# Two-layer fusion transformer with patch embedding, attention and routed expert layers

A Trainium2 kernel in raw Bass, and a series of changes to it. Each change is traced through the code, then its result is given.

The kernel embeds image patches by matrix products, joins them with text rows in `h`, and runs two attention layers over 16 samples of 68 tokens. After the first layer a top-2 router sorts tokens into 128-row expert blocks; after the second, a code selects one of eight small experts. Each engine has its own instruction stream: the sync queue loads weights, the tensor engine writes products into eight PSUM banks, the scalar and vector engines evacuate and transform them, and gpsimd does fills, elementwise work and row fetches. The attention and block loops are software pipelines in which one step works on several samples or blocks at different stages. All order between engines comes from counting semaphores such as `filled`, `patch_ps`, `qk_ps` and `xg_ps`, which only grow and are compared by `wait_ge`.

## The inputs

The reference program's inputs, by name, type and shape:

~~~text
x: float32 [16, 3, 96, 96]
txt: float32 [16, 32, 192]
L0_tok_W: float32 [192, 768]
L0_attn_norm_scale: float32 [192]
L0_attn_norm_bias: float32 [192]
L0_attn_W_attn: float32 [192, 576]
L0_attn_b_attn: float32 [576]
L0_attn_W_proj: float32 [192, 192]
L0_attn_b_proj: float32 [192]
L0_attn_sinks: float32 [12]
L0_attn_rezero: float32 [1]
L0_ffn_Wr: float32 [16, 192]
L0_ffn_W1: float32 [16, 192, 768]
L0_ffn_b1: float32 [16, 768]
L0_ffn_W2: float32 [16, 768, 192]
L0_ffn_b2: float32 [16, 192]
L1_attn_qkv_weight: float32 [576, 192]
L1_attn_qkv_bias: float32 [576]
L1_attn_proj_weight: float32 [192, 192]
L1_attn_proj_bias: float32 [192]
L1_ffn_enc_w: float32 [192, 64]
L1_ffn_enc_b: float32 [64]
L1_ffn_sw_w: float32 [64, 8]
L1_ffn_sw_b: float32 [8]
L1_ffn_w1: float32 [8, 192, 64]
L1_ffn_b1: float32 [8, 64]
L1_ffn_w2: float32 [8, 64, 192]
L1_ffn_b2: float32 [8, 192]
~~~

## The kernel

This version passes the check below. Parts that the changes do not touch are left out, as marked.

~~~python
from contextlib import ExitStack
import concourse.bass as bass
from concourse import mybir
ALU = mybir.AluOpType
ACT = mybir.ActivationFunctionType
F32 = mybir.dt.float32
BF16 = mybir.dt.bfloat16
AX_X = mybir.AxisListType.X
P = 128
B = 16
NPATCH = 36
NTXT = 32
T = NPATCH + NTXT
C = 192
C1 = C - P
HEADS = 12
HD = C // HEADS
SLOT = 32
NG = HEADS // 4
HALF = 6 * T
PF = 6
PAIR = 64 + NPATCH
E0, F0 = 16, 768
E1, R1 = 8, 64
FC = F0 // P
TOK = B * T
TOPK = 2
S = P
NBLK = (TOPK * TOK + E0 * (S - 1)) // S
NPICK = TOPK * B
MAXB = -(-TOK // S)
ROUND = 12582912.0
U32 = mybir.dt.uint32
I32 = mybir.dt.int32
RC = E1 * R1 // P
G4 = 4 * T
EPS = 1e-5
MASKED = -1.0e30
def fusion_kernel(nc, t, out):
    with ExitStack() as ctx:
        def sb(name, shape, dt=F32):
            return ctx.enter_context(nc.sbuf_tensor(name, shape, dt))
        def sem(name):
            return ctx.enter_context(nc.semaphore(name))
        bank = [ctx.enter_context(nc.psum_tensor(f"bank{i}", [P, 512], F32)) for i in range(4)]
        quad = ctx.enter_context(nc.psum_tensor("quad", [P, 4, 512], F32))
# ... lines 47 to 78 left out
        rope_a, rope_b = sb("rope_a", [T, 2 * HEADS, HD]), sb("rope_b", [T, 2 * HEADS, HD])
        qk = sb("qk", [T, 2 * HEADS, SLOT])
        qT = sb("qT", [P, NG, T])
        kT = sb("kT", [P, NG, 4, T])
# ... lines 83 to 89 left out
        XT0, XT1 = sb("XT0", [P, B * T]), sb("XT1", [C1 + 1, B * T])
        encT = sb("encT", [R1 + 1, B * T])
        lg = sb("lg", [T, B, E0])
        r1, r2, r3 = (sb(f"route{i}", [T, B, E0]) for i in range(3))
        one_hot1 = sb("one_hot1", [T, B, E1])
        oneT, oneT16 = sb("oneT", [E1, B * T]), sb("oneT16", [E1, B * T], BF16)
        sel16 = sb("sel16", [E1, RC * P], BF16)
        yT0, yT1 = sb("yT0", [P, G4]), sb("yT1", [C1, G4])
        rs = [sb(f"rs{i}", [T, B]) for i in range(4)]
        iota = sb("iota", [P, P])
        tri_in = sb("tri_in", [T, T])
        tri16, ones16 = sb("tri16", [T, T], BF16), sb("ones16", [T, T], BF16)
        tick, warm = sb("tick", [1, 1]), sb("warm", [1, 1])
        tok1, pad = sb("tok1", [T, 1]), sb("pad", [P, NBLK])
        pick = [sb(f"pick{k}", [T, B, E0]) for k in range(TOPK)]
        gates = sb("gates", [T, TOPK, B])
        picks16 = sb("picks16", [T, B, E0], BF16)
        picked = sb("picked", [T, E0])
        limits = sb("limits", [T, MAXB])
        over = sb("over", [T, E0, MAXB])
        nblk, blk_a, blk_b, first_slot = (sb(x, [T, E0]) for x in ("nblk", "blk_a", "blk_b", "first_slot"))
        place = sb("place", [T, B, E0])
        slot, blk_of, in_blk = (sb(x, [T, TOPK, B]) for x in ("slot", "blk_of", "in_blk"))
        in_hot = sb("in_hot", [T, NPICK, S], BF16)
        blk_hot = sb("blk_hot", [T, NPICK, NBLK], BF16)
# ... lines 115 to 138 left out
        patch_in = [sem(f"patch_in{i}") for i in range(B // 4)]
        tok_in, txt_in, attn_in, late_in = (sem(x) for x in ("tok_in", "txt_in", "attn_in", "late_in"))
        ln_stored, out_sent = (sem(x) for x in ("ln_stored", "out_sent"))
        picks_in = [sem(f"picks_in{i}") for i in range(B // 4)]
# ... lines 143 to 146 left out
        (pick_done, count_ps, sort_step, who_ready, rb_set, who_ps, rows_ready, idx_set, xg_ps, xs_sb, hid_ps, hid_sb,
         blk_ps, ys_done, moe_done) = (sem(x) for x in (
             "pick_done", "count_ps", "sort_step", "who_ready", "rb_set", "who_ps", "rows_ready", "idx_set", "xg_ps",
             "xs_sb", "hid_ps", "hid_sb", "blk_ps", "ys_done", "moe_done"))
        (filled, patch_ps, patch_sb, stats_done, sqrt_done, ln_step, ln_done, xn_done, xT_ps, xT_sb, v_ps, qk_ps, v_sb,
         rope_mul, qk_done, qkT_ps, q_sb, k_sb, s_ps, top_raw, top_done, s_sub, e_done, sink_done, pT_ps, pT_sb, o_ps,
         den_done, rden_done, p_done, v_set, b_added, oT_sb, y_ps, h_done) = (sem(x) for x in (
             "filled", "patch_ps", "patch_sb", "stats_done", "sqrt_done", "ln_step", "ln_done", "xn_done", "xT_ps",
             "xT_sb", "v_ps", "qk_ps", "v_sb", "rope_mul", "qk_done", "qkT_ps", "q_sb", "k_sb", "s_ps", "top_raw",
             "top_done", "s_sub", "e_done", "sink_done", "pT_ps", "pT_sb", "o_ps", "den_done", "rden_done", "p_done",
# ... lines 157 to 162 left out
        one16_done, sel_done = sem("one16_done"), sem("sel_done")
        named_done, slot_known = sem("named_done"), sem("slot_known")
        mark_sb = [sem(f"mark_sb{i}") for i in range(2)]
        ln_rows = nc.dram_tensor("ln_rows", (TOK, C), F32, kind="Internal").ap()
        y_rows = nc.dram_tensor("y_rows", (TOPK * TOK + NBLK * S, C), F32, kind="Internal").ap()
# ... lines 168 to 175 left out
        late_consts = [
            (router0[:, :], t["wrT"][0:P]), (router1[:, :], t["wrT"][P:C]),
            (iota[:, :], t["iota"].to_broadcast([P, P])),
            (tok1[:, :], t["tok1"]), (pad[:, :], t["pad"]),
            (qkv_w0[1][:, :], t["qkv1"][0:P]), (qkv_w1[1][:, :], t["qkv1"][P:C + 1]),
            (proj_w[1][:, 0, :], t["proj1"][0:P]), (proj_w[1][0:C1, 1, :], t["proj1"][P:C]), (proj_b[1][:, :], t["bproj1"].to_broadcast([T, C])),
            (enc_w0[:, :], t["encw"][0:P]), (enc_w1[:, :], t["encw"][P:C + 1]), (sw_w[:, :], t["sww"]),
            (f1_w0[:, :], t["f1w1"][0:P]), (f1_w1[:, :], t["f1w1"][P:C + 1]),
            (f1_w2[:, :, :], t["f1w2"].rearrange("(c p) n -> p c n", p=P)), (f1_b2[:, :], t["f1b2"]),
            (sel[:, :], t["sel"]),
        ]
        ATTN_IN, LATE_IN = 16 * len(attn_consts), 16 * len(late_consts)
        FILLS = 9
        def blk(m, k):
            return 2 * m + k, k % 2, m + k // 2 + 1
        def positive(x):
            return not isinstance(x, int) or x > 0
        HB, LB = B // 2, B - 4
        TURN_BANKS = [(1, 3), (4, 5)]
        def static_in(s, table):
            return isinstance(s, int) and s in table
        def keep_mark(engine, copy, i):
            engine.wait_ge(mark_ps, i + 1)
            g, c = i // RC, i % RC
            copy(marks[:, c, g * G4:(g + 1) * G4], bank[4 + i % 4][:, 0:G4]).then_inc(mark_sb[i % 2], 1)
        DEPTH = 5
        def in_flight(s, lag):
            return not isinstance(s, int) or lag <= s < B + lag
        block = ctx.enter_context(nc.Block())
        @block.sync
        def _(sp):
            sp.dma_start(w_tok[:, :, :], t["wtokT"]).then_inc(tok_in, 16)
            sp.dma_start(h[NPATCH:T, :, :], t["txt"].rearrange("b n c -> n b c")).then_inc(txt_in, 16)
            for i in range(B // 4):
                sp.dma_start(patches[:, 2 * i:2 * i + 2, :, :], t["patchT"][i]).then_inc(patch_in[i], 16)
            for dst, src in attn_consts:
                sp.dma_start(dst, src).then_inc(attn_in, 16)
            for dst, src in late_consts:
                sp.dma_start(dst, src).then_inc(late_in, 16)
            sp.wait_ge(xn_done, 2 * B)
            sp.dma_start(ln_rows.rearrange("(b t) c -> t b c", b=B), xn_all[:, :, :]).then_inc(ln_stored, 16)
            def expert_of(j):
                e = sp.value_load(expert_i[0:1, bass.ds(j, 1)], min_val=0, max_val=E0 - 1)
                return bass.ds(e, 1)
            def load_first(m, k):
                j, p, u = blk(m, k)
                e = expert_of(j)
                if positive(j - 1):
                    sp.wait_ge(hid_ps, 2 * (j - 1))
                w1 = t["w1"][e, :, :].rearrange("o k f -> (o k) f")
                sp.dma_start(w1a[p][:, :], w1[0:P]).then_inc(w1_in[p], 16)
                sp.dma_start(w1b[p][:, :], w1[P:C + 1]).then_inc(w1_in[p], 16)
            def load_second(m, k):
                j, p, u = blk(m, k)
                e = expert_of(j)
                if positive(j - 1):
                    sp.wait_ge(blk_ps, j - 1)
                    sp.wait_ge(ys_done, j - 1)
                w2 = t["w2"][e, :, :].rearrange("o p n -> (o p) n")
                sp.dma_start(w2a[p][:, :, :].rearrange("p c n -> p (c n)"), w2).then_inc(w2_in[p], 16)
                sp.dma_start(b2a[p][:, :], t["b2"][e, :].to_broadcast([P, C])).then_inc(w2_in[p], 16)
            sp.wait_ge(who_ready, 1)
            load_first(0, 0)
            load_second(0, 0)
            load_first(0, 1)
            load_second(0, 1)
            load_first(0, 2)
            load_first(0, 3)
            load_second(0, 2)
            with sp.Fori(1, NBLK // 2 - 1) as m:
                for k in range(2):
                    load_first(m, k + 2)
                    load_second(m, k + 1)
            load_second(NBLK // 2 - 1, 1)
            for p in range(2):
                sp.wait_ge(y_out[p], 16 * (NBLK // 2))
            sp.wait_ge(f_hadd, B)
            for g in range(B // 4):
                for k in range(TOPK):
                    rows = y_rows[k * TOK + g * G4:k * TOK + (g + 1) * G4].rearrange("(b t) c -> t b c", b=4)
                    sp.dma_start(yk[k][:, 4 * g:4 * g + 4, :], rows).then_inc(picks_in[g], 16)
            for g in range(B // 4):
                sp.wait_ge(yout_done, 4 * g + 4)
                sp.dma_start(out.rearrange("b n c -> n b c")[:, 4 * g:4 * g + 4, :],
                             yout[:, 4 * g:4 * g + 4, :]).then_inc(out_sent, 16)
            sp.wait_ge(out_sent, 16 * (B // 4))
        @block.gpsimd
        def _(pool):
            nc.gpsimd.memset(qk[:, :, :], 0.0).then_inc(filled, 1)
            nc.gpsimd.memset(kT[:, :, :, :], 0.0).then_inc(filled, 1)
            nc.gpsimd.memset(v_cur[:, :, :, :], 0.0).then_inc(filled, 1)
            nc.gpsimd.memset(xT1[:, :], 1.0).then_inc(filled, 1)
            nc.gpsimd.memset(XT1[:, :], 1.0).then_inc(filled, 1)
            nc.gpsimd.memset(encT[:, :], 1.0).then_inc(filled, 1)
            for p in range(2):
                nc.gpsimd.memset(xs1[p][:, :], 1.0).then_inc(filled, 1)
            nc.gpsimd.memset(ones16[:, :], 1.0).then_inc(filled, 1)
            pool.wait_ge(filled, FILLS)
            pool.wait_ge(attn_in, ATTN_IN)
            def attention(l):
                base = l * B
                def set_v(b):
                    pool.wait_ge(v_sb, base + b + 1)
                    if positive(base + b):
                        pool.wait_ge(o_ps, base + b)
                    nc.gpsimd.tensor_copy(v_cur[:, :, ::3, :],
                                          v_all[:, b, :, :].rearrange("p (a two) d -> p a two d", two=2)).then_inc(v_set, 1)
                def add_bias(b):
                    pool.wait_ge(xn_done, 2 * base + b + 1)
                    nc.gpsimd.tensor_tensor(h[:, b, :], h[:, b, :], proj_b[l][:, :], ALU.add).then_inc(b_added, 1)
                def rope_add(b):
                    pool.wait_ge(rope_mul, b + 1)
                    if positive(b):
                        pool.wait_ge(qkT_ps, b)
                    nc.gpsimd.tensor_tensor(qk[:, :, 0:HD], rope_a[:, :, :], rope_b[:, :, :],
                                            ALU.add).then_inc(qk_done, 1)
                def divide(b):
                    pool.wait_ge(rden_done, base + b + 1)
                    if positive(base + b):
                        pool.wait_ge(pT_ps, base + b)
                    nc.gpsimd.tensor_tensor(prob[:, :, :], sc[:, :, :],
                                            rden[:, :].unsqueeze(2).to_broadcast([T, HEADS, T]),
                                            ALU.mult).then_inc(p_done, 1)
                def step(s):
                    if in_flight(s, 3):
                        set_v(s - 3)
                    if in_flight(s, 0):
                        add_bias(s)
                    if l == 0 and in_flight(s, 0):
                        rope_add(s)
                    if in_flight(s, 2):
                        divide(s - 2)
                for s in range(DEPTH + 1):
                    step(s)
                with pool.Fori(DEPTH + 1, B - 1, 2) as s:
                    step(s)
                    step(s + 1)
                for s in range(B, B + DEPTH):
                    step(s)
            pool.wait_ge(rb_set, 1)
            attention(0)
            def add_ln(b):
                pool.wait_ge(xn_done, B + b + 1)
                nc.gpsimd.tensor_tensor(h[:, b, :], h[:, b, :], xn_all[:, b, :], ALU.add).then_inc(f_hadd, 1)
            with pool.Fori(0, B) as b:
                add_ln(b)
            pool.wait_ge(late_in, LATE_IN)
            nc.gpsimd.tensor_copy(sel16[:, :], sel[:, :]).then_inc(sel_done, 1)
            pool.wait_ge(slot_known, 2)
            nc.gpsimd.tensor_tensor(named[:, :, 0, :], blk_hot[:, :, :],
                                    tok1[:, 0:1].unsqueeze(2).to_broadcast([T, NPICK, NBLK]), ALU.mult).then_inc(named_done, 1)
# ... lines 327 to 329 left out
            def take_waits():
                nc.gpsimd.tensor_tensor(tick[:, :], tok1[0:1, 0:1], tok1[0:1, 0:1], ALU.add)
            def fetch(m, k, n):
# ... lines 333 to 336 left out
                pool.wait_ge(rows_ready, 1)
                nc.gpsimd.tensor_copy(idx_in[p][:, :], row_in[:, bass.ds(j, 1)]).then_inc(idx_set, 1)
                pool.wait_ge(idx_set, n)
                pool.wait_ge(ln_stored, 16)
# ... lines 341 to 343 left out
            def store(m, k, n):
# ... lines 345 to 347 left out
                pool.wait_ge(rows_ready, 1)
                nc.gpsimd.tensor_copy(idx_out[p][:, :], row_out[:, bass.ds(j, 1)]).then_inc(idx_set, 1)
                pool.wait_ge(idx_set, n)
                pool.wait_ge(ys_done, j + 1)
# ... lines 352 to 367 left out
        def _(act):
            def sqrt_var(k, lo, hi):
                act.wait_ge(ln_step, 10 * k + 5)
                nc.scalar.activation(lnv[:, 5, lo:hi], lnv[:, 4, lo:hi], ACT.Sqrt).then_inc(sqrt_done, 1)
            def attention(l, before):
                base = l * B
                def evac_qk(b):
                    act.wait_ge(qkT_ps, base + b + 1)
                    act.wait_ge(s_ps, 2 * (base + b))
                    nc.scalar.copy(qT[:, :, :], bank[3][:, 0:NG * T]).then_inc(q_sb, 1)
                    for j in range(4):
                        nc.scalar.copy(kT[SLOT * j:SLOT * j + SLOT, :, j, :],
                                       bank[3][SLOT * j:SLOT * j + SLOT, NG * T:2 * NG * T]).then_inc(k_sb, 1)
                def evac_x(b):
# ... lines 382 to 388 left out
                    else:
                        nc.scalar.copy(xT0[:, :], bank[0][:, 0:T]).then_inc(xT_sb, 1)
                        nc.scalar.copy(xT1[0:C1, :], bank[0][0:C1, T:2 * T]).then_inc(xT_sb, 1)
                def evac_p(b):
                    act.wait_ge(pT_ps, base + b + 1)
# ... lines 394 to 397 left out
                def evac_o(b):
                    act.wait_ge(o_ps, base + b + 1)
                    if positive(base + b):
                        act.wait_ge(y_ps, base + b)
                    nc.scalar.copy(oT[:, 0, :], bank[2][:, C:C + T])
                    nc.scalar.copy(oT[0:C1, 1, :], bank[2][0:C1, C + T:C + 2 * T]).then_inc(oT_sb, 1)
                def exp(b):
                    act.wait_ge(s_sub, base + b + 1)
# ... lines 406 to 409 left out
                def evac_v(b):
                    act.wait_ge(v_ps, base + b + 1)
                    nc.scalar.copy(v_all[:, b, :, 0:HD],
                                   bank[2][0:T, 0:C].rearrange("p (h d) -> p h d", d=HD)).then_inc(v_sb, 1)
                def step(s):
                    if static_in(s, before):
                        before[s]()
                    if in_flight(s, 4):
                        evac_p(s - 4)
                    if in_flight(s, 0):
                        evac_x(s)
                    if in_flight(s, 4):
                        evac_o(s - 4)
                    if in_flight(s, 1):
                        evac_qk(s - 1)
                    if in_flight(s, 2):
                        exp(s - 2)
                    if in_flight(s, 0):
                        evac_v(s)
# ... lines 429 to 433 left out
                for s in range(B, B + DEPTH):
                    step(s)
            def keep_rows(l, g):
                a, c = TURN_BANKS[g % 2]
                act.wait_ge(f_xT_ps, 4 * l + g + 1)
                nc.scalar.copy(XT0[:, g * G4:(g + 1) * G4], bank[a][:, 0:G4]).then_inc(f_xT_sb, 1)
                nc.scalar.copy(XT1[0:C1, g * G4:(g + 1) * G4], bank[c][0:C1, 0:G4]).then_inc(f_xT_sb, 1)
            act.wait_ge(filled, FILLS)
            nc.scalar.activation(warm[:, :], ones16[0:1, 0:1], ACT.Sqrt)
            sqrt_var(0, 0, HB)
            act.wait_ge(attn_in, ATTN_IN)
            attention(0, {2: lambda: sqrt_var(1, HB, B), B + 2: lambda: sqrt_var(2, 0, LB),
                          B + 4: lambda: (keep_rows(0, 0), keep_rows(0, 1))})
            sqrt_var(3, LB, B)
            keep_rows(0, 2)
            keep_rows(0, 3)
            act.wait_ge(f_route, 2)
            nc.scalar.activation(r1[:, :, :], r1[:, :, :], ACT.Exp).then_inc(f_exp, 1)
            def keep_block(m, k):
                j, p, u = blk(m, k)
                act.wait_ge(xg_ps, j + 1)
                if positive(j - 1):
                    act.wait_ge(hid_ps, 2 * (j - 1))
                nc.scalar.copy(xs0[p][:, :], bank[0][:, 0:S]).then_inc(xs_sb, 1)
                nc.scalar.copy(xs1[p][0:C1, :], bank[0][0:C1, S:2 * S]).then_inc(xs_sb, 1)
            def gelu_block(m, k):
                j, p, u = blk(m, k)
                if positive(j - 1):
                    act.wait_ge(blk_ps, j - 1)
                act.wait_ge(hid_ps, 2 * j + 1)
                nc.scalar.activation(hb[p][:, 0:4, :].rearrange("p c s -> p (c s)"), bank[1 + 2 * p][:, 0:4 * S],
                                     ACT.Gelu).then_inc(hid_sb, 1)
                act.wait_ge(hid_ps, 2 * j + 2)
                nc.scalar.activation(hb[p][:, 4:6, :].rearrange("p c s -> p (c s)"), bank[2 + 2 * p][:, 0:2 * S],
                                     ACT.Gelu).then_inc(hid_sb, 1)
            keep_block(0, 0)
            keep_block(0, 1)
            gelu_block(0, 0)
            for k in range(1, 3):
                keep_block(0, k + 1)
                gelu_block(0, k)
            with act.Fori(1, NBLK // 2 - 1) as m:
                for k in range(1, 3):
                    keep_block(m, k + 1)
                    gelu_block(m, k)
            gelu_block(NBLK // 2 - 1, 1)
            sqrt_var(4, 0, 4)
            attention(1, {2: lambda: sqrt_var(5, 4, HB), 5: lambda: sqrt_var(6, HB, B),
                          B + 2: lambda: sqrt_var(7, 0, LB), B + 4: lambda: (keep_rows(1, 0), keep_rows(1, 1))})
            sqrt_var(8, LB, B)
            def keep_code(g):
                act.wait_ge(f_enc_ps, g + 1)
                nc.scalar.copy(encT[0:R1, g * G4:(g + 1) * G4], bank[6 + g % 2][0:R1, 0:G4]).then_inc(f_enc_sb, 1)
            keep_code(0)
            keep_code(1)
            keep_rows(1, 2)
            keep_rows(1, 3)
            keep_code(2)
            keep_code(3)
            act.wait_ge(f_route, 9)
            nc.scalar.activation(r1[:, :, 0:E1], r1[:, :, 0:E1], ACT.Exp).then_inc(f_exp, 1)
            for g in range(B // 4):
                act.wait_ge(oneT_ps, g + 1)
                nc.scalar.copy(oneT[:, g * G4:(g + 1) * G4], bank[4 + g][0:E1, 0:G4]).then_inc(oneT_sb, 1)
            def gelus(g):
                if positive(g):
                    act.wait_ge(gm_done, RC * g)
                for c in range(RC):
                    act.wait_ge(f_hid_ps, g * RC + c + 1)
                    nc.scalar.activation(hid[:, c, :], bank[c][:, 0:G4], ACT.Gelu).then_inc(f_hid_sb, 1)
            def keep_yT(g):
                act.wait_ge(yT_ps, 2 * g + 1)
                if positive(g):
                    act.wait_ge(f_y_ps, 2 * g)
                nc.scalar.copy(yT0[:, :], bank[6][:, 0:G4]).then_inc(yT_sb, 1)
                act.wait_ge(yT_ps, 2 * g + 2)
                nc.scalar.copy(yT1[:, :], bank[7][0:C1, 0:G4]).then_inc(yT_sb, 1)
            for i in range(0, 8, 2):
                keep_mark(act, nc.scalar.copy, i)
            gelus(0)
            for i in range(8, 16, 2):
                keep_mark(act, nc.scalar.copy, i)
            for g in range(1, B // 4):
                gelus(g)
                keep_yT(g - 1)
            keep_yT(B // 4 - 1)
        @block.vector
        def _(dve):
            def row_stats(b):
                nc.vector.bn_stats(stats[:, b, :], h[:, b, :]).then_inc(stats_done, 1)
            def ln(k, phase, lo, hi):
                dve.wait_ge(stats_done, B * phase + hi)
                n = 10 * k
                add, sub, mul = ALU.add, ALU.subtract, ALU.mult
                nc.vector.tensor_tensor(lnv[:, 0, lo:hi], stats[:, lo:hi, 1], stats[:, lo:hi, 4], add).then_inc(ln_step, 1)
                nc.vector.tensor_tensor(lnv[:, 1, lo:hi], stats[:, lo:hi, 1], stats[:, lo:hi, 4], sub).then_inc(ln_step, 1)
                nc.vector.tensor_tensor(lnv[:, 3, lo:hi], stats[:, lo:hi, 2], stats[:, lo:hi, 5], add).then_inc(ln_step, 1)
                dve.wait_ge(ln_step, n + 3)
                nc.vector.scalar_tensor_tensor(lnv[:, 2, lo:hi], lnv[:, 1, lo:hi], 0.25, lnv[:, 1, lo:hi], mul, mul).then_inc(ln_step, 1)
                nc.vector.tensor_scalar(mean[:, lo:hi], lnv[:, 0, lo:hi], 0.5, None, mul).then_inc(ln_done, 1)
                nc.vector.tensor_scalar(lnv[:, 6, lo:hi], lnv[:, 3, lo:hi], 1.0 / C, EPS, mul, add).then_inc(ln_done, 1)
                dve.wait_ge(ln_done, 2 * k + 2)
                dve.wait_ge(ln_step, n + 4)
                nc.vector.tensor_tensor(lnv[:, 4, lo:hi], lnv[:, 6, lo:hi], lnv[:, 2, lo:hi], add).then_inc(ln_step, 1)
                dve.wait_ge(sqrt_done, k + 1)
                nc.vector.reciprocal(lnv[:, 0, lo:hi], lnv[:, 5, lo:hi]).then_inc(ln_step, 1)
                dve.wait_ge(ln_step, n + 6)
                nc.vector.tensor_tensor(lnv[:, 1, lo:hi], lnv[:, 4, lo:hi], lnv[:, 0, lo:hi], mul).then_inc(ln_step, 1)
                dve.wait_ge(ln_step, n + 7)
                nc.vector.tensor_tensor(lnv[:, 2, lo:hi], lnv[:, 1, lo:hi], lnv[:, 5, lo:hi], add).then_inc(ln_step, 1)
                dve.wait_ge(ln_step, n + 8)
                nc.vector.tensor_scalar(lnv[:, 3, lo:hi], lnv[:, 2, lo:hi], 0.5, None, mul).then_inc(ln_step, 1)
                dve.wait_ge(ln_step, n + 9)
                nc.vector.reciprocal(rstd[:, lo:hi], lnv[:, 3, lo:hi]).then_inc(ln_step, 1)
                dve.wait_ge(ln_step, n + 10)
            def normalise(b, n, also=None):
                if n is not None:
                    dve.wait_ge(xT_ps, n)
                nc.vector.tensor_scalar(xn[:, :], h[:, b, :], mean[:, bass.ds(b, 1)], rstd[:, bass.ds(b, 1)],
                                        ALU.subtract, ALU.mult).then_inc(xn_done, 1)
            def normalise_all(phase, lo, hi):
                for b in range(lo, hi):
                    nc.vector.tensor_scalar(xn_all[:, b, :], h[:, b, :], mean[:, b:b + 1], rstd[:, b:b + 1],
                                            ALU.subtract, ALU.mult).then_inc(xn_done, 1)
            def attention(l, after):
                base = l * B
                def row_max(b):
                    raw = quad[0:T, 0:2, 0:HALF].rearrange("p j (h k) -> p j h k", k=T)
                    by_bank = lambda x: x.rearrange("p (j h) -> p j h", j=2)
                    dve.wait_ge(s_ps, 2 * (base + b + 1))
                    nc.vector.tensor_reduce(by_bank(top[:, b, :]), raw, AX_X, ALU.max).then_inc(top_raw, 1)
# ... lines 565 to 574 left out
                def rope(b):
                    dve.wait_ge(qk_ps, base + b + 1)
                    x = bank[1][0:T, 0:2 * C].rearrange("p (h d) -> p h d", d=HD)
                    if l == 1:
                        dve.wait_ge(qkT_ps, base + b)
                        nc.vector.tensor_copy(qk[:, :, 0:HD], x).then_inc(rope_mul, 1)
                        return
                    if not isinstance(b, int) or b:
# ... lines 583 to 590 left out
                def residual(b):
                    dve.wait_ge(y_ps, base + b + 1)
                    dve.wait_ge(b_added, base + b + 1)
                    y = bank[0][0:T, 2 * T:2 * T + C]
                    if l == 0:
                        nc.vector.scalar_tensor_tensor(h[:, b, :], y, rezero[:, 0:1], h[:, b, :], ALU.mult,
                                                       ALU.add).then_inc(h_done, 1)
                    else:
                        nc.vector.tensor_tensor(h[:, b, :], y, h[:, b, :], ALU.add).then_inc(h_done, 1)
                    dve.wait_ge(h_done, base + b + 1)
                    row_stats(b)
                def row_sum(b):
                    dve.wait_ge(e_done, base + b + 1)
# ... lines 604 to 612 left out
                def step(s):
                    if in_flight(s, 2):
                        row_max(s - 2)
                    if in_flight(s, 0):
                        rope(s)
                    if in_flight(s + 1, 0):
                        normalise(s + 1, base + s + 1)
                    if in_flight(s, 2):
                        row_sum(s - 2)
                    if in_flight(s, 4):
                        residual(s - 4)
                    if static_in(s, after):
                        after[s]()
                if l:
                    normalise(0, base)
                for s in range(DEPTH):
                    step(s)
                with dve.Fori(DEPTH, B - 2, 2) as s:
                    step(s)
                    step(s + 1)
                for s in range(B - 1, B + DEPTH):
                    step(s)
            dve.wait_ge(txt_in, 16)
            for i in range(B // 2):
                dve.wait_ge(patch_ps, i + 1)
                nc.vector.tensor_copy(h[0:NPATCH, 2 * i, :], bank[i % 4][0:NPATCH, 0:C])
                nc.vector.tensor_copy(h[0:NPATCH, 2 * i + 1, :], bank[i % 4][64:64 + NPATCH, 0:C]).then_inc(patch_sb, 1)
                dve.wait_ge(patch_sb, i + 1)
                row_stats(2 * i)
                row_stats(2 * i + 1)
                if i == HB // 2:
                    ln(0, 0, 0, HB)
                    normalise(0, 0)
            dve.wait_ge(attn_in, ATTN_IN)
            dve.wait_ge(filled, FILLS)
            nc.vector.tensor_copy(ident16[:, :], ident[0:T, 0:T])
            nc.vector.tensor_copy(mask16[:, :].rearrange("p (h k) -> p h k", k=T),
                                  mask_in[:, :].unsqueeze(1).to_broadcast([T, 6, T]))
            nc.vector.tensor_copy(tri16[:, :], tri_in[:, :])
            nc.vector.tensor_scalar(proj_b[0][:, :], proj_b[0][:, :], rezero[:, 0:1], None, ALU.mult).then_inc(rb_set, 1)
            nc.vector.tensor_scalar(sinks4[:, :], sinks[:, :], 4.0, None, ALU.mult)
            def ln_early(k, phase):
                ln(k, phase, 0, LB)
                normalise_all(phase, 0, HB)
            def ln_late(k, phase):
                normalise_all(phase, HB, LB)
                ln(k, phase, LB, B)
                normalise_all(phase, LB, B)
            attention(0, {1: lambda: ln(1, 0, HB, B), B + 1: lambda: ln_early(2, 1)})
            ln_late(3, 1)
            dve.wait_ge(late_in, LATE_IN)
            dve.wait_ge(f_log_ps, B)
            bc = lambda x, n: x.unsqueeze(2).to_broadcast([T, B, n])
            logit0 = bank[2][0:T, 0:B * E0].rearrange("p (b e) -> p b e", e=E0)
            nexp = iota[0:T, 0:E0].unsqueeze(1).to_broadcast([T, B, E0])
            nc.vector.tensor_reduce(rs[0][:, :], logit0, AX_X, ALU.max).then_inc(f_route, 1)
            dve.wait_ge(f_route, 1)
            nc.vector.tensor_tensor(r1[:, :, :], logit0, bc(rs[0][:, :], E0), ALU.subtract).then_inc(f_route, 1)
            dve.wait_ge(f_exp, 1)
            nc.vector.tensor_reduce(rs[1][:, :], r1[:, :, :], AX_X, ALU.add).then_inc(f_route, 1)
            dve.wait_ge(f_route, 3)
# ... lines 674 to 694 left out
            def link(ins):
                steps[0] += 1
                ins.then_inc(sort_step, 1)
                dve.wait_ge(sort_step, steps[0])
# ... lines 699 to 730 left out
            tt(blk_hot[:, :, :], flat(blk_of, NBLK), iota[0:T, 0:NBLK].unsqueeze(1).to_broadcast([T, NPICK, NBLK]),
               ALU.is_equal).then_inc(slot_known, 2)
            tt(in_hot[:, :, :], flat(in_blk, S), iota[0:T, :].unsqueeze(1).to_broadcast([T, NPICK, S]),
               ALU.is_equal).then_inc(who_ready, 1)
# ... lines 735 to 798 left out
            for i in range(1, 16, 2):
                keep_mark(dve, nc.vector.tensor_copy, i)
            dve.wait_ge(mark_sb[0], 8)
            def mask_hidden(g):
# ... lines 803 to 816 left out
            for g in range(1, B // 4):
                mask_hidden(g)
                finish(g - 1)
            finish(B // 4 - 1)
        @block.tensor
        def _(pe):
            mm = nc.tensor.matmul
            def product(dst, pairs, last):
                for i, (lhsT, rhs) in enumerate(pairs):
                    ins = mm(dst, lhsT, rhs, start=(i == 0), stop=(i == len(pairs) - 1))
                if last is not None:
                    ins.then_inc(last, 1)
            def turn_x(b, n, frees):
                pe.wait_ge(xn_done, n)
                for free, free_at in frees:
                    if not isinstance(free_at, int) or free_at > 0:
                        pe.wait_ge(free, free_at)
                nc.tensor.transpose(bank[0][:, 0:T], xn[:, 0:P], ident[0:T, 0:T])
                nc.tensor.transpose(bank[0][0:C1, T:2 * T], xn[:, P:C], ident[0:T, 0:T]).then_inc(xT_ps, 1)
            def turn_rows(l, g):
                a, c = TURN_BANKS[g % 2]
                pe.wait_ge(xn_done, (2 * l + 1) * B + 4 * g + 4)
                if g >= 2:
                    pe.wait_ge(f_xT_sb, 8 * l + 2 * (g - 1))
                for j in range(4):
                    b = 4 * g + j
                    nc.tensor.transpose(bank[a][:, j * T:(j + 1) * T], xn_all[:, b, 0:P], ident[0:T, 0:T])
                    ins = nc.tensor.transpose(bank[c][0:C1, j * T:(j + 1) * T], xn_all[:, b, P:C], ident[0:T, 0:T])
                ins.then_inc(f_xT_ps, 1)
            def attention(l, after):
                base = l * B
                def turn_qk(b):
# ... lines 849 to 854 left out
                    for g in range(2 * NG):
                        ins = nc.tensor.transpose(bank[3][:, g * T:(g + 1) * T],
                                                  qk[:, 4 * g:4 * g + 4, :].rearrange("p h d -> p (h d)"),
                                                  ident[0:T, 0:T])
                    ins.then_inc(qkT_ps, 1)
# ... lines 860 to 866 left out
                def scores(b):
# ... lines 868 to 871 left out
                    for g, a, z, half in parts:
                        col = (4 * g + a) * T - half * HALF
                        first = (g, a) in ((0, 0), (1, 2))
                        ins = mm(bank[4 + half][0:T, col:col + (z - a) * T], qT[:, g, :],
                                 kT[:, g, a:z, :].rearrange("p h t -> p (h t)"), start=True, stop=(l == 1),
                                 skip_group_check=True)
                        if l == 0:
                            ins = mm(bank[4 + half][0:T, col:col + (z - a) * T], ident16[:, :],
                                     mask16[:, 0:(z - a) * T], start=False, stop=True, skip_group_check=True)
                        if z * T + 4 * g * T - half * HALF == HALF:
# ... lines 882 to 899 left out
                def values(b):
# ... lines 901 to 905 left out
                    for h0 in range(HEADS):
                        pair, half = h0 // 2, h0 % 2
                        at, col = SLOT * (pair % 4), C + (pair // 4) * T
                        ins = mm(bank[2][at:at + SLOT, col:col + T],
                                 v_cur[:, pair, 2 * half:2 * half + 2, :].rearrange("p a d -> p (a d)"),
                                 pT[:, h0, :], start=(half == 0), stop=(half == 1))
                    ins.then_inc(o_ps, 1)
                def step(s):
                    if in_flight(s, 2):
                        scores(s - 2)
                    if in_flight(s, 0):
                        turn_x(s, 2 * l * B + s + 1, [(xT_sb, 2 * (base + s)), (h_done, base + s - 4)])
                    if in_flight(s, 4):
                        values(s - 4)
                    if in_flight(s, 1):
                        turn_qk(s - 1)
                    if in_flight(s, 0):
                        qk_product(s)
                    if in_flight(s, 0):
                        v_product(s)
                    if in_flight(s, 4):
                        project(s - 4)
                    if in_flight(s, 3):
                        turn_p(s - 3)
                    if static_in(s, after):
                        after[s]()
                for s in range(DEPTH + 1):
                    step(s)
                with pe.Fori(DEPTH + 1, B - 1, 2) as s:
                    step(s)
                    step(s + 1)
                for s in range(B, B + DEPTH):
                    step(s)
            pe.wait_ge(tok_in, 16)
            for i in range(B // 2):
                if i >= 4:
                    pe.wait_ge(patch_sb, i - 3)
                pe.wait_ge(patch_in[i // 2], 16)
                product(bank[i % 4][0:PAIR, 0:C], [(patches[:, i, c, :], w_tok[:, c, :]) for c in range(PF)], patch_ps)
            pe.wait_ge(patch_sb, B // 2)
            pe.wait_ge(attn_in, ATTN_IN)
            pe.wait_ge(filled, FILLS)
            attention(0, {B + 2: lambda: (turn_rows(0, 0), turn_rows(0, 1))})
            pe.wait_ge(late_in, LATE_IN)
            def route0(g):
                pe.wait_ge(f_xT_sb, 2 * (g + 1))
# ... lines 952 to 958 left out
            turn_rows(0, 3)
            route0(2)
            route0(3)
            pe.wait_ge(pick_done, 11)
            picks = picks16[:, :, :].rearrange("p b e -> p (b e)")
            product(bank[1][0:T, 0:B * E0], [(ones16[:, :], picks)], count_ps)
            mm(bank[0][0:T, 0:B * E0], tri16[:, :], picks, start=True, stop=False, skip_group_check=True)
            for b in range(B - 1):
                later = picks16[:, b:b + 1, :].to_broadcast([T, B - 1 - b, E0])
                ins = mm(bank[0][0:T, (b + 1) * E0:B * E0].rearrange("p (b e) -> p b e", e=E0), ones16[:, :], later,
                         start=False, stop=True, skip_group_check=True)
            ins.then_inc(count_ps, 1)
            pe.wait_ge(who_ready, 2)
            pe.wait_ge(named_done, 2)
            names3 = named[:, :, :, :].rearrange("p i x j -> p i (x j)")
            for i in range(NPICK):
                ins = mm(bank[2][:, 0:2 * NBLK], in_hot[:, i, :], names3[:, i, :], start=(i == 0), stop=(i == NPICK - 1))
            ins.then_inc(who_ps, 1)
            def turn_block(m, k):
                j, p, u = blk(m, k)
                pe.wait_ge(x_in[p], 16 * u)
                if positive(j):
                    pe.wait_ge(xs_sb, 2 * j)
                nc.tensor.transpose(bank[0][:, 0:S], xg[p][:, 0:P], ident[:, :])
                nc.tensor.transpose(bank[0][0:C1, S:2 * S], xg[p][:, P:C], ident[:, :]).then_inc(xg_ps, 1)
            def hidden_block(m, k):
                j, p, u = blk(m, k)
                pe.wait_ge(w1_in[p], 32 * u)
                pe.wait_ge(xs_sb, 2 * j + 2)
                if positive(j - 1):
                    pe.wait_ge(hid_sb, 2 * (j - 1))
                for c in range(FC):
                    cols = slice(c * P, (c + 1) * P)
                    product(bank[1 + 2 * p + c // 4][:, (c % 4) * S:(c % 4 + 1) * S],
                            [(w1a[p][:, cols], xs0[p][:, :]), (w1b[p][:, cols], xs1[p][:, :])],
                            hid_ps if c in (3, FC - 1) else None)
            def down_block(m, k):
                j, p, u = blk(m, k)
                pe.wait_ge(w2_in[p], 32 * u)
                pe.wait_ge(hid_sb, 2 * j + 2)
                if positive(j - 1):
                    pe.wait_ge(ys_done, j - 1)
                product(bank[5 + p][:, 0:C], [(hb[p][:, c, :], w2a[p][:, c, :]) for c in range(FC)], blk_ps)
# ... lines 1002 to 1004 left out
            for k in range(1, 3):
                turn_block(0, k + 1)
                hidden_block(0, k)
                down_block(0, k - 1)
            with pe.Fori(1, NBLK // 2 - 1) as m:
                for k in range(1, 3):
                    turn_block(m, k + 1)
                    hidden_block(m, k)
                    down_block(m, k - 1)
            hidden_block(NBLK // 2 - 1, 1)
            down_block(NBLK // 2 - 1, 0)
            down_block(NBLK // 2 - 1, 1)
            attention(1, {B + 2: lambda: (turn_rows(1, 0), turn_rows(1, 1))})
            def encode(g):
                pe.wait_ge(f_xT_sb, 8 + 2 * (g + 1))
                if g >= 2:
                    pe.wait_ge(f_enc_sb, g - 1)
                cols = slice(g * G4, (g + 1) * G4)
                product(bank[6 + g % 2][0:R1, 0:G4], [(enc_w0[:, :], XT0[:, cols]), (enc_w1[:, :], XT1[:, cols])], f_enc_ps)
            def route1(g):
                pe.wait_ge(f_enc_sb, g + 1)
                for b in range(4 * g, 4 * g + 4):
                    product(bank[2][0:T, b * E1:(b + 1) * E1], [(encT[:, b * T:(b + 1) * T], sw_w[:, :])], f_log_ps)
            def hidden(g, own):
                cols = bass.ds(g * G4, G4)
# ... lines 1030 to 1097 left out
    def with_bias(w, b):
        return f(np.concatenate([w, b.reshape(1, -1)]))
# ... lines 1100 to 1131 left out
def kernel(**inputs):
# ... lines 1133 to 1138 left out
    for name, a in data.items():
        arrays[f"in_{name}_dram"] = a
        aps[name] = nc.dram_tensor(f"in_{name}_dram", a.shape, _mybir.dt.from_np(a.dtype), kind="ExternalInput").ap()
    out = nc.dram_tensor("out_0_dram", (B, T, C), F32, kind="ExternalOutput").ap()
# ... lines 1143 to 1146 left out
~~~

## The check

Each version is built for the chip and then run in the instruction-level simulator with its race detector on. The run must end, and the outputs must be finite and agree with the reference within bounds. A version can fail by a data race (a PSUM bank conflict among them), a semaphore race, a deadlock, NaN or inf, wrong values, a read of memory that it has not written, or a refusal by the build. The simulator fills memory that was never written with NaN and refuses most reads of bytes that still belong to an earlier tile.

## Change 1, to the kernel above

~~~diff
--- before.py
+++ after.py
@@ -99,6 +99,7 @@
         iota = sb("iota", [P, P])
         tri_in = sb("tri_in", [T, T])
         tri16, ones16 = sb("tri16", [T, T], BF16), sb("ones16", [T, T], BF16)
+        zeros = sb("zeros", [T, 512], BF16)
         tick, warm = sb("tick", [1, 1]), sb("warm", [1, 1])
         tok1, pad = sb("tok1", [T, 1]), sb("pad", [P, NBLK])
         pick = [sb(f"pick{k}", [T, B, E0]) for k in range(TOPK)]
@@ -185,7 +186,7 @@
             (sel[:, :], t["sel"]),
         ]
         ATTN_IN, LATE_IN = 16 * len(attn_consts), 16 * len(late_consts)
-        FILLS = 9
+        FILLS = 10
         def blk(m, k):
             return 2 * m + k, k % 2, m + k // 2 + 1
         def positive(x):
@@ -261,6 +262,8 @@
             sp.wait_ge(out_sent, 16 * (B // 4))
         @block.gpsimd
         def _(pool):
+            nc.gpsimd.memset(ones16[:, :], 1.0).then_inc(filled, 1)
+            nc.gpsimd.memset(zeros[:, :], 0.0).then_inc(filled, 1)
             nc.gpsimd.memset(qk[:, :, :], 0.0).then_inc(filled, 1)
             nc.gpsimd.memset(kT[:, :, :, :], 0.0).then_inc(filled, 1)
             nc.gpsimd.memset(v_cur[:, :, :, :], 0.0).then_inc(filled, 1)
@@ -269,7 +272,6 @@
             nc.gpsimd.memset(encT[:, :], 1.0).then_inc(filled, 1)
             for p in range(2):
                 nc.gpsimd.memset(xs1[p][:, :], 1.0).then_inc(filled, 1)
-            nc.gpsimd.memset(ones16[:, :], 1.0).then_inc(filled, 1)
             pool.wait_ge(filled, FILLS)
             pool.wait_ge(attn_in, ATTN_IN)
             def attention(l):
@@ -826,6 +828,10 @@
                     ins = mm(dst, lhsT, rhs, start=(i == 0), stop=(i == len(pairs) - 1))
                 if last is not None:
                     ins.then_inc(last, 1)
+            def keep_warm(n, spare):
+                for _ in range(n):
+                    mm(bank[spare][0:T, 0:512], ones16[:, 0:T], zeros[:, :],
+                       start=True, stop=True)
             def turn_x(b, n, frees):
                 pe.wait_ge(xn_done, n)
                 for free, free_at in frees:
@@ -936,6 +942,8 @@
                     step(s + 1)
                 for s in range(B, B + DEPTH):
                     step(s)
+            pe.wait_ge(filled, 2)
+            keep_warm(12, 7)
             pe.wait_ge(tok_in, 16)
             for i in range(B // 2):
                 if i >= 4:
@@ -968,12 +976,15 @@
                 ins = mm(bank[0][0:T, (b + 1) * E0:B * E0].rearrange("p (b e) -> p b e", e=E0), ones16[:, :], later,
                          start=False, stop=True, skip_group_check=True)
             ins.then_inc(count_ps, 1)
+            pe.wait_ge(slot_known, 2)
+            keep_warm(16, 7)
             pe.wait_ge(who_ready, 2)
             pe.wait_ge(named_done, 2)
             names3 = named[:, :, :, :].rearrange("p i x j -> p i (x j)")
             for i in range(NPICK):
                 ins = mm(bank[2][:, 0:2 * NBLK], in_hot[:, i, :], names3[:, i, :], start=(i == 0), stop=(i == NPICK - 1))
             ins.then_inc(who_ps, 1)
+            keep_warm(22, 7)
             def turn_block(m, k):
                 j, p, u = blk(m, k)
                 pe.wait_ge(x_in[p], 16 * u)
@@ -1014,6 +1025,7 @@
             hidden_block(NBLK // 2 - 1, 1)
             down_block(NBLK // 2 - 1, 0)
             down_block(NBLK // 2 - 1, 1)
+            keep_warm(50, 7)
             attention(1, {B + 2: lambda: (turn_rows(1, 0), turn_rows(1, 1))})
             def encode(g):
                 pe.wait_ge(f_xT_sb, 8 + 2 * (g + 1))
~~~

The change adds a zeros buffer, moves the ones16 memset to the front, raises FILLS to 10, and issues result-less keep_warm matmuls into bank[7] at four points on the tensor engine. Two things are to be checked: whether every reader of bank[7] has finished before each keep_warm call writes it, and whether filled at 2 guarantees that both ones16 and zeros are written.

At the first call bank[7] holds no product; the patch products behind it use `bank[i % 4]`. Ahead of the second call, `route0(3)` has passed `pe.wait_ge(f_xT_sb, 2 * (g + 1))`, and its eighth count comes from `keep_rows(0, 3)`, behind all of the scalar engine's attention(0). `slot_known` at 2 comes from the vector engine behind its attention(0). Both queues are strict FIFO (the Trainium skill, "PSUM — Partial Sum Buffer"), so layer 0's PSUM reads are over. Up to the fourth call the printed expert blocks use banks 0 to 6. Later readers such as `keep_code(1)` wait for matmuls behind the calls, and matmuls complete in program order. No reader of bank[7] is open at any call.

The pool issues the memsets of ones16 and zeros first, each adding 1. Every Q7 core takes instructions in order, and one counts only when all eight cores have finished, so `filled` at 2 means these two. Ten memsets meet FILLS = 10. The new `slot_known` wait closes no circle: the pool's `named_done` increment, awaited just after, already needs that count.

Verdict: it passes the check.

Result: the version passed the check.

## Change 2, to the kernel above

~~~diff
--- before.py
+++ after.py
@@ -623,8 +623,7 @@
                         residual(s - 4)
                     if static_in(s, after):
                         after[s]()
-                if l:
-                    normalise(0, base)
+                normalise(0, base)
                 for s in range(DEPTH):
                     step(s)
                 with dve.Fori(DEPTH, B - 2, 2) as s:
@@ -632,17 +631,6 @@
                     step(s + 1)
                 for s in range(B - 1, B + DEPTH):
                     step(s)
-            dve.wait_ge(txt_in, 16)
-            for i in range(B // 2):
-                dve.wait_ge(patch_ps, i + 1)
-                nc.vector.tensor_copy(h[0:NPATCH, 2 * i, :], bank[i % 4][0:NPATCH, 0:C])
-                nc.vector.tensor_copy(h[0:NPATCH, 2 * i + 1, :], bank[i % 4][64:64 + NPATCH, 0:C]).then_inc(patch_sb, 1)
-                dve.wait_ge(patch_sb, i + 1)
-                row_stats(2 * i)
-                row_stats(2 * i + 1)
-                if i == HB // 2:
-                    ln(0, 0, 0, HB)
-                    normalise(0, 0)
             dve.wait_ge(attn_in, ATTN_IN)
             dve.wait_ge(filled, FILLS)
             nc.vector.tensor_copy(ident16[:, :], ident[0:T, 0:T])
@@ -651,6 +639,15 @@
             nc.vector.tensor_copy(tri16[:, :], tri_in[:, :])
             nc.vector.tensor_scalar(proj_b[0][:, :], proj_b[0][:, :], rezero[:, 0:1], None, ALU.mult).then_inc(rb_set, 1)
             nc.vector.tensor_scalar(sinks4[:, :], sinks[:, :], 4.0, None, ALU.mult)
+            for i in range(B // 2):
+                dve.wait_ge(patch_ps, i + 1)
+                nc.vector.tensor_copy(h[0:NPATCH, 2 * i, :], bank[i % 2][0:NPATCH, 0:C])
+                nc.vector.tensor_copy(h[0:NPATCH, 2 * i + 1, :], bank[i % 2][64:64 + NPATCH, 0:C]).then_inc(patch_sb, 1)
+                dve.wait_ge(patch_sb, i + 1)
+                row_stats(2 * i)
+                row_stats(2 * i + 1)
+                if i == HB // 2 - 1:
+                    ln(0, 0, 0, HB)
             def ln_early(k, phase):
                 ln(k, phase, 0, LB)
                 normalise_all(phase, 0, HB)
@@ -658,7 +655,7 @@
                 normalise_all(phase, HB, LB)
                 ln(k, phase, LB, B)
                 normalise_all(phase, LB, B)
-            attention(0, {1: lambda: ln(1, 0, HB, B), B + 1: lambda: ln_early(2, 1)})
+            attention(0, {1: lambda: ln(1, 0, HB, B), B + 2: lambda: ln_early(2, 1)})
             ln_late(3, 1)
             dve.wait_ge(late_in, LATE_IN)
             dve.wait_ge(f_log_ps, B)
~~~

The change moves the vector engine's patch copies after its constant setup, reads them from bank[i % 2], drops the txt_in wait, and shifts ln(0), normalise(0) and ln_early. Two things are to be checked: whether the text rows of h have landed before row_stats reads them, and whether each copy into h reads the bank that the tensor engine's patch product wrote for that i.

`row_stats(0)` reads all 68 rows of `h[:, 0, :]` after counts of `patch_ps` and `patch_sb`. The text load is issued ahead of the patch loads on the sync queue. It fills 32 partitions and so spreads over 16 DMA engines; the declaration of `patches` is left out, but at 128 partitions a patch load spreads over the same 16. The Trainium skill's "DMA: Bandwidth & Descriptors" states that an engine's semaphore increment lands only after every earlier write from that engine. `patch_in[0]` at 16, which the first product awaits, therefore covers the text rows.

The tensor engine still writes product i to `bank[i % 4]`, while copy i now reads `bank[i % 2]`. Copy 2 waits for `patch_ps` at 3, which orders it behind products 0 to 2, and reads bank[0]. Product 4 also writes bank[0], on partitions 0 to 99, and needs only `patch_sb` at 1, which copy 0 supplies, and `patch_in[2]`.

Product 4 can therefore write bank[0] while copy 2 reads its partitions 0 to 35: a PSUM bank conflict. Copies 2, 3, 6 and 7 also take another pair's product, but that surfaces only when the outputs are compared.

Verdict: it fails with a data race.

Result: the version failed with a data race.

~~~text
PsumBankConflict: PSUM bank conflict (core 0): DVE READ(bank0) and the earlier PE WRITE(bank0) both use PSUM bank 0, partitions 0-31, and nothing orders them: the earlier instruction is PE instruction #28 and engine DVE is only synchronized with PE instructions through #18. Two engines may not access one 2048-byte PSUM bank within the same 32-partition quadrant at the same time, reads included and whether or not their bytes overlap (here partitions 0-99 on PE and 0-35 on DVE): the bank is one single-ported RAM per partition and the hardware does not arbitrate. On trn2 the NEFF runs to completion and NRT reports TRAINIUM_NC_ERROR_TYPE_PSUM_COLLISION (NRT_EXEC_COMPLETED_WITH_ERR, code 1004), a colliding read can return corrupted data and a colliding Activation or DVE write is mostly dropped; measured for every pairing of a PE write, an Activation read or write and a DVE read or write in one block, clean across quadrants and across banks. Order the two with a semaphore wait, or put them on different banks. (neuron-cc's scheduler fences such pairs, in a pass concourse does not run; Tile serializes the accesses to each PSUM bank.)
[cut]
~~~

## Change 3, on top of change 1

~~~diff
--- before.py
+++ after.py
@@ -186,7 +186,7 @@
             (sel[:, :], t["sel"]),
         ]
         ATTN_IN, LATE_IN = 16 * len(attn_consts), 16 * len(late_consts)
-        FILLS = 10
+        FILLS = 9
         def blk(m, k):
             return 2 * m + k, k % 2, m + k // 2 + 1
         def positive(x):
@@ -262,8 +262,6 @@
             sp.wait_ge(out_sent, 16 * (B // 4))
         @block.gpsimd
         def _(pool):
-            nc.gpsimd.memset(ones16[:, :], 1.0).then_inc(filled, 1)
-            nc.gpsimd.memset(zeros[:, :], 0.0).then_inc(filled, 1)
             nc.gpsimd.memset(qk[:, :, :], 0.0).then_inc(filled, 1)
             nc.gpsimd.memset(kT[:, :, :, :], 0.0).then_inc(filled, 1)
             nc.gpsimd.memset(v_cur[:, :, :, :], 0.0).then_inc(filled, 1)
@@ -272,6 +270,7 @@
             nc.gpsimd.memset(encT[:, :], 1.0).then_inc(filled, 1)
             for p in range(2):
                 nc.gpsimd.memset(xs1[p][:, :], 1.0).then_inc(filled, 1)
+            nc.gpsimd.memset(ones16[:, :], 1.0).then_inc(filled, 1)
             pool.wait_ge(filled, FILLS)
             pool.wait_ge(attn_in, ATTN_IN)
             def attention(l):
@@ -830,7 +829,7 @@
                     ins.then_inc(last, 1)
             def keep_warm(n, spare):
                 for _ in range(n):
-                    mm(bank[spare][0:T, 0:512], ones16[:, 0:T], zeros[:, :],
+                    mm(bank[spare][0:T, 0:512], ones16[:, 0:T], qk[:, 0:8, :].bitcast(BF16).rearrange("p h d -> p (h d)"),
                        start=True, stop=True)
             def turn_x(b, n, frees):
                 pe.wait_ge(xn_done, n)
@@ -942,7 +941,7 @@
                     step(s + 1)
                 for s in range(B, B + DEPTH):
                     step(s)
-            pe.wait_ge(filled, 2)
+            pe.wait_ge(filled, FILLS)
             keep_warm(12, 7)
             pe.wait_ge(tok_in, 16)
             for i in range(B // 2):
~~~

The change drops the zeros memset, returns the ones16 memset to the end with FILLS at 9, and makes keep_warm stream a BF16 view of qk after filled reaches FILLS. Two things are to be checked: whether every keep_warm read of qk is ordered against the writes by rope_add and rope, and whether what those bits leave in bank[7] reaches no reader.

The first call waits for `filled` at 9, so the memset of qk is complete. `rope(0)` then waits for `qk_ps`, counted by products behind that call, and `rope_add(0)` waits for `rope_mul`. The second and third calls stand behind the transposes of `turn_qk(15)`, which read the same final contents of qk on the same engine. Layer 1's `rope` writes qk only at `qk_ps` = 17, behind the fourth call. The reads are ordered.

qk is F32, and `qk[:, 0:8, :]` gives 8 * 32 = 256 words a row, or 512 BF16 halves. At the first call all are zero. After attention(0), columns 0:16 of each slot hold rope sums: 68 * 8 * 16 = 8704 words. The low half of each puts eight mantissa bits where BF16 keeps its exponent. One pattern in 256 is all ones, so about 34 halves read as NaN or inf.

`keep_warm(16, 7)` thus feeds nonfinite operands from qk to the matmul, and the check refuses them. On a chip bank[7] would be overwritten before use: `turn_p` starts afresh on the region `evac_p` reads, and `encode(1)` on the region `keep_code(1)` reads.

Verdict: it produces NaN or inf.

Result: the version produced NaN or inf.

~~~text
NonfiniteError: qk has 26 nan elements, 0.07467830882352941%
~~~

## Change 4, on top of change 1

~~~diff
--- before.py
+++ after.py
@@ -942,7 +942,7 @@
                     step(s + 1)
                 for s in range(B, B + DEPTH):
                     step(s)
-            pe.wait_ge(filled, 2)
+            pe.wait_ge(filled, FILLS)
             keep_warm(12, 7)
             pe.wait_ge(tok_in, 16)
             for i in range(B // 2):
~~~

The change makes the tensor engine wait for filled to reach FILLS, instead of 2, before its first keep_warm call. Two things are to be checked: whether filled can reach FILLS from gpsimd memsets that wait on nothing the tensor engine produces later, and whether ones16 and zeros are both written once that wait passes.

The pool block opens with ten memsets: ones16, zeros, qk, kT, v_cur, xT1, XT1, encT and xs1 twice. Each carries `.then_inc(filled, 1)`, so the total is 10, equal to FILLS. The pool's first waits, `pool.wait_ge(filled, FILLS)` and `pool.wait_ge(attn_in, ATTN_IN)`, stand behind all ten. While the tensor engine is held, the vector engine waits for `patch_ps` and the scalar engine for `filled` itself, ahead of `sqrt_var(0, 0, HB)`. No memset waits for either count, so `filled` reaches 10 and no circle closes.

The increments for ones16 and zeros are two of those ten, and each is given on completion. A count of 10 cannot be reached without both, so `keep_warm(12, 7)` finds its stationary and moving operands written. The other three calls stand behind this wait on the same queue and have the same cover. The existing `pe.wait_ge(filled, FILLS)` ahead of attention(0) is then already met. The change only starts the first matmuls later.

Verdict: it passes the check.

Result: the version passed the check.

## Change 5, on top of change 1

~~~diff
--- before.py
+++ after.py
@@ -186,7 +186,7 @@
             (sel[:, :], t["sel"]),
         ]
         ATTN_IN, LATE_IN = 16 * len(attn_consts), 16 * len(late_consts)
-        FILLS = 10
+        FILLS = 9
         def blk(m, k):
             return 2 * m + k, k % 2, m + k // 2 + 1
         def positive(x):
~~~

The change lowers FILLS from 10 to 9 and leaves the ten gpsimd memsets that increment filled as they are. Two things are to be checked: whether filled at 9 covers every buffer that the engines use straight after that wait, and whether the memset of xs1[1] is ordered before the copies in keep_block and the reads in hidden_block by some other chain.

The ten memsets run in the order ones16, zeros, qk, kT, v_cur, xT1, XT1, encT, xs1[0], xs1[1]. Each Q7 core works through its queue in order, so `filled` at 9 covers the first nine. Behind that wait the scalar engine reads ones16 for `warm`, the pool goes on to v_cur and qk, the vector engine in layer 1 to qk, and the tensor engine to attention(0). All of these buffers lie among the nine; only xs1[1] is left uncovered.

xs1[1] is next written by `keep_block(0, 1)`. The pool's `add_bias(0)` stands behind the tenth memset on the pool's in-order queue and increments `b_added`. `residual(0)` waits for `b_added` at 1 and then increments `h_done`. `turn_x` at s = 5 waits for `h_done` at 1 on the tensor engine, far ahead of `turn_block(0, 1)`, whose transposes bring `xg_ps` to 2. `keep_block(0, 1)` waits for that 2, so its copies follow the memset. `hidden_block(0, 1)` waits for `xs_sb` at 4 and reads after both.

Verdict: it passes the check.

Result: the version passed the check.
